# A change to a kernel

A Trainium2 kernel in raw Bass. Each change is traced through the code before it is run; then its result is given, and at the end why.

## The inputs

From the reference program:

~~~python
kernel_name = 'mk_adj_ffn_d4_adj_r2_86b6fa'
~~~

The reference program's inputs, by name, type and shape:

~~~text
x: float32 [1354, 256]
adj: float32 [1354, 1354]
L0_gnn_W: float32 [256, 256]
L0_gnn_b: float32 [256]
L0_ffn_Wg: float32 [256, 8]
L0_ffn_W1: float32 [8, 256, 512]
L0_ffn_b1: float32 [8, 512]
L0_ffn_W2: float32 [8, 512, 256]
L0_ffn_b2: float32 [8, 256]
L1_ffn_gate_w: float32 [8, 256]
L1_ffn_gate_b: float32 [8]
L1_ffn_sw1: float32 [2, 1024, 256]
L1_ffn_sb1: float32 [2, 1024]
L1_ffn_sw2: float32 [2, 256, 1024]
L1_ffn_sb2: float32 [2, 256]
L1_ffn_rw1: float32 [8, 1024, 256]
L1_ffn_rb1: float32 [8, 1024]
L1_ffn_rw2: float32 [8, 256, 1024]
L1_ffn_rb2: float32 [8, 256]
L2_gnn_W_node: float32 [256, 256]
L2_gnn_b_node: float32 [256]
L2_gnn_K: float32 [4, 256, 256]
L2_gnn_A_self: float32 [4, 256]
L2_gnn_A_neigh: float32 [4, 256]
L2_ffn_in_proj_w: float32 [1024, 256]
L2_ffn_conv_w: float32 [512, 1, 4]
L2_ffn_conv_b: float32 [512]
L2_ffn_x_proj_w: float32 [48, 512]
L2_ffn_dt_proj_w: float32 [512, 16]
L2_ffn_dt_proj_b: float32 [512]
L2_ffn_A_log: float32 [512, 16]
L2_ffn_D_skip: float32 [512]
L2_ffn_out_proj_w: float32 [256, 512]
L2_ffn_moe_w1: float32 [2, 512, 256]
L2_ffn_moe_b1: float32 [2, 512]
L2_ffn_moe_w2: float32 [2, 256, 512]
L2_ffn_moe_b2: float32 [2, 256]
L3_gnn_W_sa: float32 [256, 256]
L3_gnn_a_sa: float32 [1, 512]
L3_gnn_W_gcnb: float32 [256, 256]
L3_gnn_b_gcnb: float32 [256]
L3_gnn_Wa: float32 [1, 512]
L3_gnn_ba: float32 [1]
L3_gnn_Wb: float32 [1, 512]
L3_gnn_bb: float32 [1]
L3_ffn_Wr: float32 [256, 8]
L3_ffn_W1: float32 [8, 256, 1024]
L3_ffn_b1: float32 [8, 1024]
L3_ffn_W2: float32 [8, 1024, 256]
L3_ffn_b2: float32 [8, 256]
~~~

## The kernel

This version passes the check below. Parts that the changes do not touch are left out, as marked.

~~~python
from contextlib import ExitStack
# ... lines 2 to 7 stand in the diff
P = 128
N = 1354
D = 256
KD = D // P
NT = -(-N // P)
LAST = N - (NT - 1) * P
CW = 512
NC = -(-N // CW)
TPC = CW // P
XC = D + 4
# ... lines 18 to 26 left out
H_BANKS, Y_BANKS = 4, 2
CHUNK_W = [min(CW, N - c * CW) for c in range(NC)]
CHUNK_T = [range(c * TPC, min((c + 1) * TPC, NT)) for c in range(NC)]
def rows(t):
    return P if t < NT - 1 else LAST
FFN = {"f0": (8, 4), "f1": (10, 8), "f2": (2, 4), "f3": (8, 8)}
T_ITEMS = KD * NC
# ... lines 34 to 50 left out
H0, Y0 = {}, {}
_h = _y = 0
for _name, _nh, _ny in STAGES:
    H0[_name], Y0[_name] = _h, _y
# ... lines 55 to 60 stand in the diff
def build(nc, a, out):
    ctx = ExitStack()
# ... lines 63 to 82 stand in the diff
        bias0 = sb("bias0", [P, D])
        bias3 = sb("bias3", [P, D])
# ... lines 85 to 92 left out
        malog = sb("malog", [P, DB * DS])
        mA = sb("mA", [P, DB * DS])
# ... lines 95 to 100 stand in the diff
        gmx = sb("gmx", [P, NT])
        gsum = sb("gsum", [P, NT])
# ... lines 103 to 112 left out
        tmp = sb("tmp", [P, 2, D])
        xT3 = xT[:, :].rearrange("p (k n) -> p k n", k=KD)
# ... lines 115 to 136 stand in the diff
                        for i in range(3)]
        o += 3 * DB * MW
# ... lines 139 to 152 left out
        psH = [ctx.enter_context(nc.psum_tensor(f"psH{i}", [P, 512], F32)) for i in range(H_BANKS)]
        psY = [ctx.enter_context(nc.psum_tensor(f"psY{i}", [P, 512], F32)) for i in range(Y_BANKS)]
        psM = [ctx.enter_context(nc.psum_tensor(f"psM{i}", [P, 512], F32)) for i in range(2)]
        psB, psC = psY, psM
        x_in = sem("x_in")
        adj_in = [sem(f"adj_in{j}") for j in range(NT)]
        const_in = sem("const_in")
# ... lines 160 to 166 stand in the diff
        y_used = sem("y_used")
        chain = sem("chain")
# ... lines 169 to 174 left out
        b_added = sem("b_added")
# ... lines 176 to 204 left out
        block = ctx.enter_context(nc.Block())
        @block.sync
        def _(sp):
# ... lines 208 to 232 stand in the diff
            load_rest("f1")
            load_first("f2", "f1")
            load_first("f3", "f2")
            load_rest("f3")
            sp.wait_ge(y_used, Y_BANKS + Y_END)
            sp.dma_start(out[0:(NT - 1) * P, :].rearrange("(t p) d -> p t d", p=P), x[:, 0:NT - 1, :]).then_inc(out_done, DMA)
            sp.dma_start(out[(NT - 1) * P:N, :], x[0:LAST, NT - 1, :]).then_inc(out_done, DMA)
            sp.wait_ge(out_done, 2 * DMA)
        @block.gpsimd
        def _(pool):
            n_const = 0
            for dst, key in ((ident[:, :], "ident"), (ones[:, :], "ones"), (before[:, :], "before"), (wgate[:, :, :, :], "wgate"),
                             (bnode[:, :], "bnode"), (mcw[:, :, :], "mcw"), (mcb[:, :], "mcb"), (mdb[:, :], "mdb"),
                             (mds[:, :], "mds"), (malog[:, :], "malog")):
                pool.dma_start(dst, a[key]).then_inc(const_in, DMA)
                n_const += 1
            for dst, key, w in ((bias0[:, :], "bias0", D), (bias3[:, :], "bias3", D), (bgate[:, :], "bgate", 8), (bab[:, :], "bab", 2)):
                pool.dma_start(dst, a[key].broadcast_to([P, w])).then_inc(const_in, DMA)
                n_const += 1
            assert n_const == N_CONST
            pool.dma_start(g0w, a["g0w"]).then_inc(gw_in, DMA)
            pool.wait_ge(part_done, 1)
            pool.wait_ge(y_used, Y_BANKS + Y0["f0"])
# ... lines 256 to 270 stand in the diff
            pe.sem_inc(y_done, 1)
            pe.wait_ge(const_in, DMA * N_CONST)
            def transposes(src, stage, ln):
                pe.wait_ge(ln_out, LN[ln] + 1)
                i = H0[stage]
                for k in range(KD):
                    for c in range(NC):
                        pe.wait_ge(h_used, i + 1)
# ... lines 279 to 281 left out
                        last.then_inc(h_done, 1)
                        i += 1
                pe.wait_ge(h_used, H_BANKS + i)
            def gate_logits(stage):
                g = GATE[stage]
                for t in range(NT):
                    for k in range(KD):
                        last = nc.tensor.matmul(psM[0][:, t * 8:(t + 1) * 8], xT3[:, k, t * P:(t + 1) * P],
                                                wgate[:, g, k, :], start=(k == 0), stop=(k == KD - 1))
# ... lines 291 to 335 stand in the diff
                    for j in range(NT):
                        last = nc.tensor.matmul(psY[y % Y_BANKS][0:rows(t), 0:cols],
                                                src[0:rows(j), j, t * P - off:t * P - off + rows(t)],
                                                values[0:rows(j), j, 0:cols], start=(j == 0), stop=(j == NT - 1))
                    last.then_inc(y_done, 1)
                    y += 1
                return y
            def project(y, src3, w3, blocks, cols):
                for t in range(NT):
                    pe.wait_ge(y_used, y + 1)
# ... lines 346 to 348 left out
                    last.then_inc(y_done, 1)
# ... lines 350 to 353 left out
            for c in range(NC):
                pe.wait_ge(h_used, i + 1)
                for j in range(NT):
                    pe.wait_ge(adj_in[j], DMA)
                    last = nc.tensor.matmul(psH[i % H_BANKS][:, 0:CHUNK_W[c]], ones[:, :],
                                            adj3[:, j, c * CW:c * CW + CHUNK_W[c]], start=(j == 0), stop=(j == NT - 1))
                last.then_inc(h_done, 1)
                i += 1
            pe.wait_ge(gw_in, DMA)
# ... lines 363 to 370 left out
            for c in range(NC):
                pe.wait_ge(blk, c + 1)
                y = attend(y, CHUNK_T[c], block3[c % 2], c * CW, xn, D + 1)
            transposes(xn, "t_f1", "f1")
# ... lines 375 to 381 stand in the diff
                    pe.wait_ge(h_used, i + 1)
                    for k in range(KD):
                        last = nc.tensor.matmul(psH[i % H_BANKS][:, 0:CHUNK_W[c]], g2n[:, k, k2 * P:(k2 + 1) * P],
                                                xT3[:, k, c * CW:c * CW + CHUNK_W[c]], start=(k == 0), stop=(k == KD - 1))
                    last.then_inc(h_done, 1)
                    i += 1
            pe.wait_ge(h_used, H_BANKS + i)
# ... lines 389 to 395 left out
            pe.wait_ge(mw_in, 4 * DMA)
            i = H0["mamba_in"] + T_ITEMS
            for d in range(DB):
                for c in range(NC):
                    pe.wait_ge(h_used, i + 1)
# ... lines 401 to 448 left out
            pe.wait_ge(m_y, NC + 1)
            project(Y0["mamba_out"], xs, mwo, DB, D)
            transposes(xh, "t_f2", "f2")
            ffn("f2")
            transposes(xn, "g3", "g3")
            pe.wait_ge(gw_in, 8 * DMA)
            for k2 in range(KD):
                for k in range(KD):
                    last = nc.tensor.matmul(psM[0][:, 2 * k2:2 * k2 + 2], g3t[:, k, k2 * P:(k2 + 1) * P], g3a[:, k, :],
                                            start=(k == 0), stop=(k == KD - 1))
            last.then_inc(a_done, 1)
# ... lines 460 to 462 left out
            for c in range(NC):
                pe.wait_ge(h_used, i + 1)
# ... lines 465 to 467 left out
                last.then_inc(h_done, 1)
# ... lines 469 to 471 left out
            pe.wait_ge(adj_again, DMA)
# ... lines 473 to 480 left out
        def _(act):
            act.sem_inc(h_used, H_BANKS)
            n_own = [0]
            def own(ins):
                n_own[0] += 1
                ins.then_inc(act_chain, 1)
                act.wait_ge(act_chain, n_own[0])
            def ln_root(ln):
                act.wait_ge(ln_var, LN[ln] + 1)
                nc.scalar.activation(std[:, :], var[:, :], ACT.Sqrt).then_inc(ln_std, 1)
# ... lines 491 to 542 stand in the diff
            take_transposes("g2")
            i = H0["g2"] + T_ITEMS
# ... lines 545 to 576 left out
            with act.Fori(0, NC) as c:
                i = H0["mamba_scan"]
                act.wait_ge(m_y, c + 1)
                nc.scalar.activation(dbcc[:, :], dbc[:, bass.ds(c * MW, MW)], ACT.Copy).then_inc(m_dbc, 1)
                for d in range(DB):
                    act.wait_ge(h_done, c * (2 * DB) + (i + d + 1))
                    nc.scalar.activation(delta[:, d, :], psH[(i + d) % H_BANKS][:, 0:MW], ACT.Abs, bias=mdb[:, d:d + 1])\
                        .then_inc(act_chain, 1)
                    nc.scalar.activation(u[:, d, :], psH[(i + d) % H_BANKS][:, 0:MW], ACT.Relu, bias=mdb[:, d:d + 1])\
                        .then_inc(h_used, 1)
                act.wait_ge(act_chain, c * DB + (n_own[0] + DB))
                nc.scalar.activation(delta[:, :, :], delta[:, :, :], ACT.Exp, scale=-1.0).then_inc(sp_ready, 1)
                for d in range(DB):
                    act.wait_ge(h_done, c * (2 * DB) + (i + DB + d + 1))
                    nc.scalar.activation(zg[:, d, :], psH[(i + DB + d) % H_BANKS][:, 0:MW], ACT.Silu).then_inc(h_used, 1)
                act.wait_ge(m_chain, c * M_CHAIN + (len(LOG1P) + 1))
                for n in range(DS):
                    act.wait_ge(m_hc, c * DS + (n + 1))
                    for d in range(DB):
# ... lines 596 to 603 stand in the diff
            for c in range(NC):
                take(H0["g3"] + T_ITEMS + c, row[:, c * CW:c * CW + CHUNK_W[c]], CHUNK_W[c])
            for c in range(NC):
                act.wait_ge(blk_raw, NC + c + 1)
                b = block3[c % 2][:, :, 0:CHUNK_W[c]]
                nc.scalar.activation(b, b, ACT.Exp, scale=-1.0).then_inc(blk_exp, 1)
                if c == 1:
                    act.wait_ge(za_ready, 1)
                    nc.scalar.activation(sig[:, :, :], sig[:, :, :], ACT.Sigmoid).then_inc(za_sig, 1)
# ... lines 613 to 625 stand in the diff
            tt, ts, stt = nc.vector.tensor_tensor, nc.vector.tensor_scalar, nc.vector.scalar_tensor_tensor
            def own(ins):
                n_own[0] += 1
                ins.then_inc(chain, 1)
                dve.wait_ge(chain, n_own[0])
            def layernorm(src, dst, ln):
# ... lines 632 to 637 left out
                ts(var[:, :], mv[:, :, 1], EPS, None, ALU.add).then_inc(ln_var, 1)
                dve.wait_ge(ln_std, LN[ln] + 1)
                own(nc.vector.reciprocal(rstd[:, :], std[:, :]))
                for t in range(NT):
# ... lines 642 to 652 stand in the diff
                def per_token(v):
                    return v[:, :].unsqueeze(2).broadcast_to([P, NT, 8])
                if biased:
                    own(tt(lg[:, :, :], logits, wide(bgate[:, :], NT, 8), ALU.add))
                else:
                    own(nc.vector.tensor_copy(lg[:, :, :], logits))
                own(nc.vector.tensor_reduce(gmx[:, :], lg[:, :, :], AX_X, ALU.max))
                tt(lg[:, :, :], lg[:, :, :], per_token(gmx), ALU.subtract).then_inc(g_shift, 1)
                dve.wait_ge(g_exp, g + 1)
                own(nc.vector.tensor_reduce(gsum[:, :], pr[:, :, :], AX_X, ALU.add))
                own(nc.vector.reciprocal(gsum[:, :], gsum[:, :]))
                own(tt(pr[:, :, :], pr[:, :, :], per_token(gsum), ALU.mult))
                c0, c1 = (v.rearrange("p (t e f) -> p t e f", e=8, f=8) for v in cmp)
                pf = pr[:, :, :].unsqueeze(2).broadcast_to([P, NT, 8, 8])
                pe_ = pr[:, :, :].unsqueeze(3).broadcast_to([P, NT, 8, 8])
                tt(c0, pf, pe_, ALU.is_gt)
                own(tt(c1, pf, pe_, ALU.is_equal))
                c1f = cmp[1].rearrange("p (t e) -> p t e", e=64)
                own(tt(c1f, c1f, wide(before[:, :], NT, 64), ALU.mult))
                own(tt(cmp[0], cmp[0], cmp[1], ALU.add))
                own(nc.vector.tensor_reduce(rank[:, :, :], c0, AX_X, ALU.add))
                own(stt(gates[:, :, 0:8], rank[:, :, :], 2.0, pr[:, :, :], ALU.is_lt, ALU.mult))
                if renorm:
# ... lines 676 to 708 stand in the diff
            dve.wait_ge(const_in, DMA * N_CONST)
            dve.wait_ge(adj_in[0], DMA)
            ts(cnt, adj3[:, 0, :], 0.0, None, ALU.is_gt)
            own(nc.vector.tensor_copy(mxp, adj3[:, 0, :]))
            for j in range(1, NT):
                dve.wait_ge(adj_in[j], DMA)
                stt(cnt, adj3[:, j, :], 0.0, cnt, ALU.is_gt, ALU.add)
                own(tt(mxp[0:rows(j), :], mxp[0:rows(j), :], adj3[0:rows(j), j, :], ALU.max))
            dve.sem_inc(part_done, 1)
            own(nc.vector.memset(deg[:, :], 0.0))
            dve.wait_ge(h_used, H_BANKS + H0["g0"] + T_ITEMS + NC)
            for t in range(NT):
                r = rows(t)
                own(tt(dscr[0:r, 0:r], rsum[0:r, t * P:t * P + r], ident[0:r, 0:r], ALU.mult))
                own(nc.vector.tensor_reduce(deg[0:r, t:t + 1], dscr[0:r, 0:r], AX_X, ALU.add))
            ts(dinv[:, :], deg[:, :], 1e-35, None, ALU.max).then_inc(deg_max, 1)
# ... lines 725 to 728 left out
            for t in range(NT):
                dve.wait_ge(y_done, y + 2)
                ts(V3[0:rows(t), t, 0:D], psY[y % Y_BANKS][0:rows(t), 0:D], dinv[0:rows(t), t:t + 1], None, ALU.mult).then_inc(y_used, 1)
                y += 1
            dve.wait_ge(y_used, Y_BANKS + y)
            dve.sem_inc(v_ready, 1)
            for t in range(NT):
                r = rows(t)
                dve.wait_ge(y_done, y + 2)
                stt(tmp[0:r, t % 2, :], psY[y % Y_BANKS][0:r, 0:D], dinv[0:r, t:t + 1], bias0[0:r, :], ALU.mult, ALU.add).then_inc(y_used, 1)
                y += 1
                dve.wait_ge(y_used, Y_BANKS + y)
# ... lines 741 to 750 stand in the diff
            own(nc.vector.reciprocal(nB, nB))
            def block1(c):
# ... lines 753 to 755 left out
                tt(b, b, av, ALU.add).then_inc(blk, 1)
            def take1(c):
                for t in CHUNK_T[c]:
                    r, y = rows(t), Y0["g1"] + t
                    dve.wait_ge(y_done, y + 2)
                    own(nc.vector.reciprocal(rc[0:r, 0, 0:1], psY[y % Y_BANKS][0:r, D:D + 1]))
                    stt(x[0:r, t, :], psY[y % Y_BANKS][0:r, 0:D], rc[0:r, 0, 0:1], x[0:r, t, :], ALU.mult, ALU.add).then_inc(y_used, 1)
                    dve.wait_ge(y_used, Y_BANKS + y + 1)
            block1(0)
            block1(1)
            take1(0)
            block1(2)
# ... lines 768 to 774 stand in the diff
            dve.wait_ge(gw_in, 3 * DMA)
            own(tt(g2k[:, 0], g2k[:, 0], g2k[:, 1], ALU.add))
            own(tt(g2k[:, 0], g2k[:, 0], g2k[:, 2], ALU.add))
            own(tt(g2k[:, 0], g2k[:, 0], g2k[:, 3], ALU.add))
            ts(g2k[:, 0], g2k[:, 0], 0.25, None, ALU.mult).then_inc(kmean, 1)
            own(ts(row[:, 0:N], row[:, 0:N], -1.0, 1.0, ALU.mult, ALU.add))
            own(ts(row[:, 0:N], row[:, 0:N], NEG, None, ALU.mult))
            def block2(c):
                b, w = block3[c % 2][:, :, 0:CHUNK_W[c]], CHUNK_W[c]
                own(ts(b, adj3[:, :, c * CW:c * CW + w], -1.0, 1.0, ALU.mult, ALU.add))
                stt(b, b, NEG, wide(row[:, c * CW:c * CW + w], NT, w), ALU.mult, ALU.subtract).then_inc(blk_raw, 1)
            def take2(c):
                for t in CHUNK_T[c]:
                    r, y = rows(t), Y0["g2"] + NT + t
                    dve.wait_ge(y_done, y + 2)
                    own(nc.vector.reciprocal(rc[0:r, 0, 0:1], psY[y % Y_BANKS][0:r, D:D + 1]))
                    ts(tmp[0:r, 0, :], psY[y % Y_BANKS][0:r, 0:D], rc[0:r, 0, 0:1], 0.0, ALU.mult, ALU.max).then_inc(y_used, 1)
                    dve.wait_ge(y_used, Y_BANKS + y + 1)
# ... lines 793 to 825 left out
            with dve.Fori(0, NC) as c:
# ... lines 827 to 837 left out
                for n in range(DS):
# ... lines 839 to 848 left out
                    tt(hC[n % 2], hS, wide(psC[n % 2][:, 0:MW], DB, MW), ALU.mult).then_inc(m_hc, 1)
                dve.wait_ge(m_acc, c * DS + DS)
                for d in range(DB):
                    last = stt(dBx[:, d, :], xs[:, d, bass.ds(c * MW, MW)], mds[:, d:d + 1],
                               psH[(H0["mamba_scan"] + d) % H_BANKS][:, 0:MW], ALU.mult, ALU.add)
                mown(last)
                tt(xs[:, :, bass.ds(c * MW, MW)], dBx, zg[:, :, :], ALU.mult).then_inc(m_y, 1)
                assert m[0] == M_CHAIN
            for t in range(NT):
                r, y = rows(t), Y0["mamba_out"] + t
                dve.wait_ge(y_done, y + 2)
                tt(xh[0:r, t, :], psY[y % Y_BANKS][0:r, 0:D], xh[0:r, t, :], ALU.add).then_inc(y_used, 1)
            all_taken("f2")
# ... lines 862 to 870 stand in the diff
            for t in range(NT):
                dve.wait_ge(y_done, y + 2)
                nc.vector.tensor_copy(V3[0:rows(t), t, 0:D + 2], psY[y % Y_BANKS][0:rows(t), 0:D + 2]).then_inc(y_used, 1)
                y += 1
            for t in range(NT):
                r = rows(t)
                dve.wait_ge(y_done, y + 2)
                nc.vector.tensor_copy(xn[0:r, t, 0:D], psY[y % Y_BANKS][0:r, 0:D])
                nc.vector.tensor_copy(xn[0:r, t, D + 1:XC], psY[y % Y_BANKS][0:r, D + 1:XC]).then_inc(y_used, 1)
                y += 1
            dve.wait_ge(y_used, Y_BANKS + y)
            dve.sem_inc(v_ready, 1)
            dve.wait_ge(h_used, H_BANKS + H0["g3"] + T_ITEMS + NC)
            dve.wait_ge(adj_again, DMA)
            def block3_(c):
                b, w = block3[c % 2][:, :, 0:CHUNK_W[c]], CHUNK_W[c]
                own(tt(b, wide(row[:, c * CW:c * CW + w], NT, w), xn[:, :, D + 1:D + 2].broadcast_to([P, NT, w]), ALU.add))
                stt(b, b, 0.01, b, ALU.mult, ALU.max).then_inc(blk_raw, 1)
# ... lines 889 to 899 left out
            def take_a(c):
                for t in CHUNK_T[c]:
                    r, y = rows(t), ya + NT + t
                    dve.wait_ge(y_done, y + 2)
# ... lines 904 to 907 left out
                    stt(XB[0:r, t, :], psY[y % Y_BANKS][0:r, 0:D], rc[0:r, t % 2, 0:1], XB[0:r, t, :], ALU.mult, ALU.add).then_inc(y_used, 1)
# ... lines 909 to 914 left out
            dve.wait_ge(y_used, Y_BANKS + ya + NT)
            own(tt(sig[:, :, :], sig[:, :, :], wide(bab[:, :], NT, 2), ALU.add))
            dve.sem_inc(za_ready, 1)
            mask3(1)
            dve.wait_ge(za_sig, 1)
            take_a(0)
            block3_(2)
            mask3(2)
            take_a(1)
            take_a(2)
            dve.wait_ge(y_used, Y_BANKS + Y0["t_f3"])
            dve.sem_inc(fin_ready, 1)
            dve.wait_ge(fin_sig, 1)
# ... lines 928 to 934 stand in the diff
         -0.13674769705756462, 0.07836166802050314, -0.02958850739350184, 0.005253457797072649)
M_CHAIN = len(LOG1P) + 2 + 2 * DS + 1
def kernel(**inputs):
# ... lines 938 to 944 left out
    def experts(w):
# ... lines 946 to 954 left out
    g3sa = i["L3_gnn_W_sa"]
# ... lines 956 to 959 left out
        "before": np.tile(np.tril(np.ones((8, 8), f), -1).reshape(1, 64), (P, 1)),
# ... lines 961 to 993 left out
~~~

## The check

Each version is built for the chip and then run in the instruction-level simulator with its race detector on. The run must end, and the outputs must be finite and agree with the reference within bounds. A version can fail by a data race, a semaphore race, a deadlock, NaN or inf, wrong values, a read of memory that it has not written, or a refusal by the build. The simulator fills memory that was never written with NaN and refuses most reads of bytes that still belong to an earlier tile. The race detector takes semaphore waits and drains, with what follows from them, as order. Queue order serves between TensorE's matmuls and transposes, except in the row-tile case below; on another engine it does not order a compute instruction's write after an earlier compute instruction's read, whatever the distance. It also counts as data races, when nothing orders them, two engines on one PSUM bank and 32-partition quadrant, reads included; two matmuls from different row tiles of one tiling mode into one bank and quadrant; and two Pool instructions in which different Q7 cores both read or both write the same 16 partitions, the cores being counted from each operand's start partition. A wait on an engine's compute instruction covers its earlier compute instructions. Most reads of SBUF or PSUM bytes last written under another tensor's name are refused, padding included.

## Change 1, to the kernel above

~~~diff
--- before.py
+++ after.py
@@ -2,6 +2,7 @@
 import concourse.bass as bass
 from concourse import mybir
 F32 = mybir.dt.float32
+F16 = mybir.dt.float16
 ALU = mybir.AluOpType
 ACT = mybir.ActivationFunctionType
 AX_X = mybir.AxisListType.X
@@ -55,6 +56,15 @@
     _h, _y = _h + _nh, _y + _ny
 Y_END = _y
 LOADS0 = {"f0": 0, "f1": 8, "f2": 18, "f3": 20}
+XS, WS, HS = 256.0, 256.0, 64.0
+PIECE = 1024
+PIECES = {k: 2 * fb * KD * P // PIECE for k, (_, fb) in FFN.items()}
+PIECE0, ITEM0 = {}, {}
+_p = _i = 0
+for _name, (_e, _fb) in FFN.items():
+    PIECE0[_name], ITEM0[_name] = _p, _i
+    _p, _i = _p + _e * PIECES[_name], _i + _e * NC * _fb
+X_SPLIT0 = {"f0": 0, "f1": 1, "f2": 2, "f3": 3}
 LN = {n: i for i, n in enumerate(["g0", "f0", "g1", "f1", "g2", "m_a", "m_b", "f2", "g3", "f3"])}
 GATE = {"f0": 0, "f1": 1, "f3": 2}
 DMA = 16
@@ -63,20 +73,22 @@
     with ctx:
         def sb(name, shape):
             return ctx.enter_context(nc.sbuf_tensor(name, shape, F32))
+        def sb16(name, shape):
+            return ctx.enter_context(nc.sbuf_tensor(name, shape, F16))
         def sem(name):
             return ctx.enter_context(nc.semaphore(name))
         x = sb("x", [P, NT, D])
         xn = sb("xn", [P, NT, XC])
         xT = sb("xT", [P, KD * NT * P])
         adjT = sb("adjT", [P, NT * N])
-        w1 = sb("w1", [P, 2, KD * 1024])
-        w2 = sb("w2", [P, 2, 8 * D])
+        wparts = sb16("wparts", [P, 2, 2, 2, 8 * D])
+        stage = sb("stage", [P, 2, PIECE])
         b1 = sb("b1", [P, 2, 8])
         b2 = sb("b2", [P, 2, D])
         work = sb("work", [P, 2 * NT * CW])
         V = sb("V", [P, NT * XC])
         row = sb("row", [P, MN])
-        gw = sb("gw", [P, 10 * D])
+        gw = sb("gw", [P, KD * D])
         ident = sb("ident", [P, P])
         ones = sb("ones", [P, P])
         before = sb("before", [P, 64])
@@ -95,6 +107,7 @@
         carry = sb("carry", [P, DB * DS])
         dbcc = sb("dbcc", [48, MW])
         gates = sb("gates", [P, NT, 10])
+        gates_s = sb("gates_s", [P, NT, 10])
         lg = sb("lg", [P, NT, 8])
         pr = sb("pr", [P, NT, 8])
         rank = sb("rank", [P, NT, 8])
@@ -115,22 +128,26 @@
         adj3 = adjT[:, :].rearrange("p (j n) -> p j n", j=NT)
         V3 = V[:, :].rearrange("p (j n) -> p j n", j=NT)
         block3 = [work[:, h * NT * CW:(h + 1) * NT * CW].rearrange("p (j n) -> p j n", j=NT) for h in range(2)]
-        hT = [work[:, h * 8 * CW:(h + 1) * 8 * CW].rearrange("p (f n) -> p f n", f=8) for h in range(2)]
+        hT = {fb: [[work[:, h * fb * CW:(h + 1) * fb * CW].bitcast(F16)[:, q * fb * CW:(q + 1) * fb * CW]
+                    .rearrange("p (f n) -> p f n", f=fb) for q in range(2)] for h in range(2)] for fb in (4, 8)}
+        x16 = [work[:, 8192:8192 + KD * NT * P].bitcast(F16)[:, q * KD * NT * P:(q + 1) * KD * NT * P]
+               .rearrange("p (k n) -> p k n", k=KD) for q in range(2)]
+        hraw = xn[:, :, :].rearrange("p t n -> p (t n)")[:, 0:4 * CW].rearrange("p (r n) -> p r n", r=4)
         cnt = work[:, 4096:4096 + N]
-        hT4 = [work[:, h * 4 * CW:(h + 1) * 4 * CW].rearrange("p (f n) -> p f n", f=4) for h in range(2)]
         mxp = work[:, 4096 + N:4096 + 2 * N]
         rsum = work[:, 4096 + 2 * N:4096 + 3 * N]
-        cmp = [work[:, 8192 + 704 * i:8192 + 704 * (i + 1)] for i in range(2)]
+        cmp = [V[:, N + 704 * i:N + 704 * (i + 1)] for i in range(2)]
         nB = V[:, 0:N]
         dscr = tmp[:, 0, 0:P]
         g0w = gw[:, 0:KD * D].rearrange("p (k n) -> p k n", k=KD)
         g2n = gw[:, 0:KD * D].rearrange("p (k n) -> p k n", k=KD)
-        g2k = gw[:, KD * D:5 * KD * D].rearrange("p (h k n) -> p h k n", h=4, k=KD)
-        g3r = gw[:, 0:KD * XC].rearrange("p (k n) -> p k n", k=KD)
-        g3l = gw[:, 520:520 + KD * XC].rearrange("p (k n) -> p k n", k=KD)
-        g3t = gw[:, 1040:1040 + KD * D].rearrange("p (k n) -> p k n", k=KD)
-        g3a = gw[:, 1552:1552 + 4].rearrange("p (k n) -> p k n", k=KD)
-        uT3 = block3[1][:, 0:KD * 3, :].rearrange("p (k c) n -> p k (c n)", k=KD)
+        spare = block3[1].rearrange("p j n -> p (j n)")
+        g2k = spare[:, 3072:3072 + 4 * KD * D].rearrange("p (h k n) -> p h k n", h=4, k=KD)
+        g3r = spare[:, 0:KD * XC].rearrange("p (k n) -> p k n", k=KD)
+        g3l = spare[:, 520:520 + KD * XC].rearrange("p (k n) -> p k n", k=KD)
+        g3t = spare[:, 1040:1040 + KD * D].rearrange("p (k n) -> p k n", k=KD)
+        g3a = spare[:, 1552:1552 + 4].rearrange("p (k n) -> p k n", k=KD)
+        uT3 = spare[:, 0:3072].rearrange("p (k n) -> p k n", k=KD)
         xs = adjT[:, 0:DB * MN].rearrange("p (d n) -> p d n", d=DB)
         o = DB * MN
         delta, u, zg = [adjT[:, o + i * DB * MW:o + (i + 1) * DB * MW].rearrange("p (d n) -> p d n", d=DB)
@@ -160,7 +177,14 @@
         gw_in = sem("gw_in")
         mw_in = sem("mw_in")
         adj_again = sem("adj_again")
-        w_in = [sem(f"w_in{s}") for s in range(2)]
+        b_in = [sem(f"b_in{s}") for s in range(2)]
+        st_in = [sem(f"st_in{s}") for s in range(2)]
+        w_hi = sem("w_hi")
+        w_split = sem("w_split")
+        x_hi = sem("x_hi")
+        x_split = sem("x_split")
+        h_hi = sem("h_hi")
+        h_split = sem("h_split")
         h_done = sem("h_done")
         h_used = sem("h_used")
         y_done = sem("y_done")
@@ -208,25 +232,28 @@
             sp.dma_start(x[:, :, :], a["x"]).then_inc(x_in, DMA)
             for j in range(NT):
                 sp.dma_start(adj3[:, j, :], a["adj"][:, j, :]).then_inc(adj_in[j], DMA)
-            def load_expert(stage, e, slot):
-                _, fb = FFN[stage]
-                k = stage[1]
-                sp.dma_start(w1[:, slot, 0:KD * fb * P], a[f"w1_{k}"][bass.ds(e, 1)].rearrange("a p f -> (a p) f")).then_inc(w_in[slot], DMA)
-                sp.dma_start(w2[:, slot, 0:fb * D], a[f"w2_{k}"][bass.ds(e, 1)].rearrange("a p f -> (a p) f")).then_inc(w_in[slot], DMA)
-                sp.dma_start(b1[:, slot, 0:fb], a[f"b1_{k}"][bass.ds(e, 1)].rearrange("a p f -> (a p) f")).then_inc(w_in[slot], DMA)
-                sp.dma_start(b2[:, slot, :], a[f"b2_{k}"][bass.ds(e, 1)].broadcast_to([P, D])).then_inc(w_in[slot], DMA)
-            def load_first(stage, before_stage):
+            def load_expert(stage_, e, slot, q):
+                k, n = stage_[1], PIECES[stage_]
+                fb = FFN[stage_][1]
+                sp.dma_start(b1[:, slot, 0:fb], a[f"b1_{k}"][bass.ds(e, 1)].rearrange("a p f -> (a p) f")).then_inc(b_in[slot], DMA)
+                sp.dma_start(b2[:, slot, :], a[f"b2_{k}"][bass.ds(e, 1)].broadcast_to([P, D])).then_inc(b_in[slot], DMA)
+                for i in range(n):
+                    w = a[f"w{1 + i // (n // 2)}_{k}"][bass.ds(e, 1)].rearrange("a p f -> (a p) f")
+                    o_ = i % (n // 2) * PIECE
+                    sp.wait_ge(w_split, q + (i + 1))
+                    sp.dma_start(stage[:, i % 2, :], w[:, o_:o_ + PIECE]).then_inc(st_in[i % 2], DMA)
+            def load_first(stage_, before_stage):
                 for s in range(2):
                     if before_stage:
                         n = FFN[before_stage][0]
                         sp.wait_ge(y_used, Y_BANKS + Y0[before_stage] + NT * (n - 1 + s))
-                    load_expert(stage, s, s)
-            def load_rest(stage):
-                n = FFN[stage][0]
+                    load_expert(stage_, s, s, PIECE0[stage_] + s * PIECES[stage_])
+            def load_rest(stage_):
+                n = FFN[stage_][0]
                 with sp.Fori(1, n // 2) as pair:
                     for s in range(2):
-                        sp.wait_ge(y_used, pair * 2 * NT + (Y_BANKS + Y0[stage] + NT * (s - 1)))
-                        load_expert(stage, pair * 2 + s, s)
+                        sp.wait_ge(y_used, pair * 2 * NT + (Y_BANKS + Y0[stage_] + NT * (s - 1)))
+                        load_expert(stage_, pair * 2 + s, s, pair * (2 * PIECES[stage_]) + (PIECE0[stage_] + s * PIECES[stage_]))
             load_first("f0", None)
             load_rest("f0")
             load_first("f1", "f0")
@@ -256,15 +283,17 @@
             pool.partition_all_reduce(nB, cnt, P, bass.bass_isa.ReduceOp.add).then_inc(all_done, 1)
             pool.partition_all_reduce(row[:, 0:N], mxp, P, bass.bass_isa.ReduceOp.max).then_inc(all_done, 1)
             pool.dma_start(g2n, a["g2n"]).then_inc(gw_in, DMA)
+            pool.wait_ge(y_used, Y_BANKS + Y0["g2"])
             pool.dma_start(g2k, a["g2k"]).then_inc(gw_in, DMA)
             pool.wait_ge(blk_exp, NC)
             for dst, key in ((mwin, "mwin"), (mwx, "mwx"), (mwdt, "mwdt"), (mwo, "mwo")):
                 pool.dma_start(dst, a[key]).then_inc(mw_in, DMA)
-            for dst, key in ((g3r[:, :, 0:D], "g3sa"), (g3r[:, :, D + 2:D + 4], "g3x"), (g3l[:, :, 0:D + 2], "g3l"),
-                             (g3t, "g3t"), (g3a, "g3a")):
-                pool.dma_start(dst, a[key]).then_inc(gw_in, DMA)
             pool.wait_ge(y_used, Y_BANKS + Y0["f2"])
             pool.dma_start(adjT[:, :], a["adj"].rearrange("p j n -> p (j n)")).then_inc(adj_again, DMA)
+            pool.wait_ge(y_used, Y_BANKS + Y0["g3"])
+            for dst, key in ((g3t, "g3t"), (g3a, "g3a"), (g3l[:, :, 0:D + 2], "g3l"), (g3r[:, :, 0:D], "g3sa"),
+                             (g3r[:, :, D + 2:D + 4], "g3x")):
+                pool.dma_start(dst, a[key]).then_inc(gw_in, DMA)
             pool.wait_ge(adj_again, DMA)
         @block.tensor
         def _(pe):
@@ -291,45 +320,46 @@
                 last.then_inc(g_done, 1)
             def ffn(stage):
                 experts, fb = FFN[stage]
-                hbuf = hT4 if fb == 4 else hT
-                h0, y0 = H0[stage], Y0[stage]
-                per_h, per_y = 2 * NC * fb, 2 * NT
+                h0, y0, i0 = H0[stage], Y0[stage], ITEM0[stage]
+                per_h, per_y, per_w = 2 * NC * fb, 2 * NT, 2 * PIECES[stage]
+                parts = ((0, 0), (0, 1), (1, 0))
+                pe.wait_ge(x_split, X_SPLIT0[stage] + 1)
                 def body(pair):
                     def hidden(s, c):
-                        w = w1[:, s, 0:KD * fb * P].rearrange("p (k f) -> p k f", k=KD)
                         for f in range(fb):
                             i = (s * NC + c) * fb + f
                             pe.wait_ge(h_used, pair * per_h + (h0 + i + 1))
                             for k in range(KD):
-                                last = nc.tensor.matmul(psH[(h0 + i) % H_BANKS][:, 0:CHUNK_W[c]],
-                                                        w[:, k, f * P:(f + 1) * P],
-                                                        xT3[:, k, c * CW:c * CW + CHUNK_W[c]],
-                                                        start=(k == 0), stop=(k == KD - 1))
+                                for wq, xq in parts:
+                                    last = nc.tensor.matmul(psH[(h0 + i) % H_BANKS][:, 0:CHUNK_W[c]],
+                                                            wparts[:, s, 0, wq, (k * fb + f) * P:(k * fb + f + 1) * P],
+                                                            x16[xq][:, k, c * CW:c * CW + CHUNK_W[c]],
+                                                            start=(k == wq == xq == 0), stop=(k == KD - 1 and wq == 1))
                             last.then_inc(h_done, 1)
                     def output(s, c):
-                        w = w2[:, s, 0:fb * D].rearrange("p (f n) -> p f n", f=fb)
-                        pe.wait_ge(h_used, pair * per_h + (H_BANKS + h0 + (s * NC + c + 1) * fb))
+                        pe.wait_ge(h_split, pair * (per_h // 2) + (2 + (i0 + (s * NC + c + 1) * fb) // 2))
                         for n, t in enumerate(CHUNK_T[c]):
                             i = s * NT + t
                             pe.wait_ge(y_used, pair * per_y + (y0 + i + 1))
                             for f in range(fb):
-                                last = nc.tensor.matmul(psY[(y0 + i) % Y_BANKS][0:rows(t), 0:D],
-                                                        hbuf[(s * NC + c) % 2][:, f, n * P:n * P + rows(t)],
-                                                        w[:, f, :], start=(f == 0), stop=(f == fb - 1))
+                                for hq, wq in parts:
+                                    last = nc.tensor.matmul(psY[(y0 + i) % Y_BANKS][0:rows(t), 0:D],
+                                                            hT[fb][(s * NC + c) % 2][hq][:, f, n * P:n * P + rows(t)],
+                                                            wparts[:, s, 1, wq, f * D:(f + 1) * D],
+                                                            start=(f == hq == wq == 0), stop=(f == fb - 1 and hq == 1))
                             last.then_inc(y_done, 1)
                     order = [(s, c) for s in range(2) for c in range(NC)]
                     for n, (s, c) in enumerate(order):
                         if c == 0:
-                            pe.wait_ge(w_in[s], pair * (4 * DMA) + 4 * DMA * (LOADS0[stage] // 2 + 1))
+                            pe.wait_ge(w_split, pair * per_w + (2 + PIECE0[stage] + (s + 1) * PIECES[stage]))
                         hidden(s, c)
                         if n:
                             output(*order[n - 1])
                     output(*order[-1])
-                if experts == 2:
-                    body(0)
-                else:
-                    with pe.Fori(0, experts // 2) as pair:
+                if experts > 2:
+                    with pe.Fori(0, experts // 2 - 1) as pair:
                         body(pair)
+                body(experts // 2 - 1)
             def attend(y, tiles, src, off, values, cols):
                 for t in tiles:
                     pe.wait_ge(y_used, y + 1)
@@ -375,7 +405,7 @@
             gate_logits("f1")
             ffn("f1")
             transposes(xn, "g2", "g2")
-            pe.wait_ge(gw_in, 3 * DMA)
+            pe.wait_ge(gw_in, 2 * DMA)
             i = H0["g2"] + T_ITEMS
             for k2 in range(KD):
                 for c in range(NC):
@@ -491,52 +521,67 @@
             def take(i, dst, width, func=ACT.Copy, rows_=P, **kw):
                 act.wait_ge(h_done, i + 1)
                 nc.scalar.activation(dst, psH[i % H_BANKS][0:rows_, 0:width], func, **kw).then_inc(h_used, 1)
-            def take_transposes(stage):
+            def take_transposes(stage, split=False):
                 i = H0[stage]
                 for k in range(KD):
                     for c in range(NC):
                         w = len(CHUNK_T[c]) * P
+                        if split:
+                            act.wait_ge(h_done, i + 1)
+                            last = nc.scalar.activation(x16[0][:, k, c * CW:c * CW + w], psH[i % H_BANKS][:, 0:w], ACT.Copy, scale=XS)
+                            last.then_inc(x_hi, 1)
                         take(i, xT3[:, k, c * CW:c * CW + w], w)
                         i += 1
+            def weights_hi(stage_, pair, e, i):
+                n = PIECES[stage_]
+                q = PIECE0[stage_] + e * n + i
+                act.wait_ge(st_in[i % 2], pair * (n * DMA) + (q // 2 + 1) * DMA)
+                dst = wparts[:, e % 2, i // (n // 2), 0, i % (n // 2) * PIECE:(i % (n // 2) + 1) * PIECE]
+                nc.scalar.activation(dst, stage[:, i % 2, :], ACT.Copy, scale=WS).then_inc(w_hi, 1)
+            def first_weights_hi(stage_):
+                for i in range(PIECES[stage_]):
+                    weights_hi(stage_, 0, 0, i)
             def gate_exp(stage, scale):
                 act.wait_ge(g_shift, GATE[stage] + 1)
                 nc.scalar.activation(pr[:, :, :], lg[:, :, :], ACT.Exp, scale=scale).then_inc(g_exp, 1)
-            def ffn(stage, func):
-                experts, fb = FFN[stage]
-                hbuf = hT4 if fb == 4 else hT
-                h0, y0 = H0[stage], Y0[stage]
-                def body(pair):
-                    tiles = 0
+            def ffn(stage_, func):
+                experts, fb = FFN[stage_]
+                h0, i0 = H0[stage_], ITEM0[stage_]
+                def body(pair, last_pair):
                     for s in range(2):
-                        act.wait_ge(w_in[s], pair * (4 * DMA) + 4 * DMA * (LOADS0[stage] // 2 + 1))
+                        act.wait_ge(b_in[s], pair * (2 * DMA) + 2 * DMA * (LOADS0[stage_] // 2 + 1))
                         for c in range(NC):
-                            act.wait_ge(y_done, pair * (2 * NT) + (1 + y0 + tiles - len(CHUNK_T[(c - 1) % NC])))
-                            tiles += len(CHUNK_T[c])
                             for f in range(fb):
-                                i = h0 + (s * NC + c) * fb + f
-                                act.wait_ge(h_done, pair * (2 * NC * fb) + (i + 1))
-                                nc.scalar.activation(hbuf[(s * NC + c) % 2][:, f, 0:CHUNK_W[c]], psH[i % H_BANKS][:, 0:CHUNK_W[c]],
-                                                     func, bias=b1[:, s, f:f + 1]).then_inc(h_used, 1)
-                if experts == 2:
-                    body(0)
-                else:
-                    with act.Fori(0, experts // 2) as pair:
-                        body(pair)
+                                i = (s * NC + c) * fb + f
+                                if f % 2 == 0:
+                                    act.wait_ge(h_split, pair * (NC * fb) + ((i0 + i) // 2 + 1))
+                                act.wait_ge(h_done, pair * (2 * NC * fb) + (h0 + i + 1))
+                                nc.scalar.activation(hraw[:, (i0 + i) % 4, 0:CHUNK_W[c]], psH[(h0 + i) % H_BANKS][:, 0:CHUNK_W[c]],
+                                                     func, bias=b1[:, s, f:f + 1], scale=1.0 / (XS * WS)).then_inc(h_used, 1)
+                            if c == 1 and not (s == 1 and last_pair):
+                                for i in range(PIECES[stage_]):
+                                    weights_hi(stage_, pair, s + 1, i)
+                if experts > 2:
+                    with act.Fori(0, experts // 2 - 1) as pair:
+                        body(pair, False)
+                body(experts // 2 - 1, True)
             ln_root("g0")
             take_transposes("g0")
             for c in range(NC):
                 take(H0["g0"] + T_ITEMS + c, rsum[:, c * CW:c * CW + CHUNK_W[c]], CHUNK_W[c])
             act.wait_ge(deg_max, 1)
             nc.scalar.activation(dsq[:, :], dinv[:, :], ACT.Sqrt).then_inc(deg_root, 1)
+            first_weights_hi("f0")
             ln_root("f0")
-            take_transposes("t_f0")
+            take_transposes("t_f0", split=True)
             gate_exp("f0", 1.0)
             ffn("f0", ACT.Gelu_apprx_tanh)
             act.wait_ge(all_done, 1)
             nc.scalar.activation(nB, nB, ACT.Sqrt).then_inc(cnt_root, 1)
             ln_root("g1")
+            first_weights_hi("f1")
             ln_root("f1")
-            take_transposes("t_f1")
+            take_transposes("t_f1", split=True)
             gate_exp("f1", 1.0)
             ffn("f1", ACT.Gelu)
             ln_root("g2")
@@ -596,8 +641,9 @@
                         last = nc.scalar.activation(dA[n % 2][:, d, :], delta[:, d, :], ACT.Exp, scale=mA3[:, n, d:d + 1])
                     last.then_inc(m_dA, 1)
             n_own[0] += NC * DB
+            first_weights_hi("f2")
             ln_root("f2")
-            take_transposes("t_f2")
+            take_transposes("t_f2", split=True)
             ffn("f2", ACT.Relu)
             ln_root("g3")
             take_transposes("g3")
@@ -613,13 +659,16 @@
             act.wait_ge(fin_ready, 1)
             nc.scalar.activation(XB[:, 0:NT - 1, :], XB[:, 0:NT - 1, :], ACT.Sigmoid)
             nc.scalar.activation(XB[0:LAST, NT - 1, :], XB[0:LAST, NT - 1, :], ACT.Sigmoid).then_inc(fin_sig, 1)
+            first_weights_hi("f3")
             ln_root("f3")
-            take_transposes("t_f3")
+            take_transposes("t_f3", split=True)
             gate_exp("f3", 1.0 / 2.5)
             ffn("f3", ACT.Gelu_apprx_tanh)
         @block.vector
         def _(dve):
             dve.sem_inc(y_used, Y_BANKS)
+            dve.sem_inc(w_split, 2)
+            dve.sem_inc(h_split, 2)
             dve.sem_inc(m_y, 1)
             dve.sem_inc(m_hc, 2)
             n_own = [0]
@@ -642,11 +691,23 @@
                     last = ts(dst[:, t, 0:D], src[:, t, 0:D], mv[:, t, 0:1], rstd[:, t:t + 1], ALU.subtract, ALU.mult)
                 last.then_inc(ln_out, 1)
                 dve.wait_ge(ln_out, LN[ln] + 1)
+            def weights_lo(stage_, pair, e, i):
+                n = PIECES[stage_]
+                dve.wait_ge(w_hi, pair * (2 * n) + (PIECE0[stage_] + e * n + i + 1))
+                hi, lo = (wparts[:, e % 2, i // (n // 2), q, i % (n // 2) * PIECE:(i % (n // 2) + 1) * PIECE] for q in range(2))
+                stt(lo, stage[:, i % 2, :], WS, hi, ALU.mult, ALU.subtract).then_inc(w_split, 1)
+            def first_weights_lo(stage_):
+                for i in range(PIECES[stage_]):
+                    weights_lo(stage_, 0, 0, i)
+            def split_x(stage_):
+                dve.wait_ge(x_hi, T_ITEMS * (X_SPLIT0[stage_] + 1))
+                dve.wait_ge(h_used, H_BANKS + H0["t_" + stage_] + T_ITEMS)
+                stt(x16[1], xT3, XS, x16[0], ALU.mult, ALU.subtract).then_inc(x_split, 1)
             def all_taken(stage):
                 dve.wait_ge(y_used, Y_BANKS + Y0[stage])
             def wide(ap, n, w):
                 return ap.unsqueeze(1).broadcast_to([P, n, w])
-            def gating(stage, biased, shared, renorm):
+            def gating(stage, biased, renorm):
                 g = GATE[stage]
                 dve.wait_ge(g_done, g + 1)
                 logits = psM[0][:, 0:NT * 8].rearrange("p (t e) -> p t e", e=8)
@@ -676,33 +737,51 @@
                     own(nc.vector.tensor_reduce(gsum[:, :], gates[:, :, 0:8], AX_X, ALU.add))
                     own(nc.vector.reciprocal(gsum[:, :], gsum[:, :]))
                     own(tt(gates[:, :, 0:8], gates[:, :, 0:8], per_token(gsum), ALU.mult))
-                if shared:
-                    own(nc.vector.memset(gates[:, :, 8:10], 1.0))
-            n_bias = {"f0": 0, "f1": 8, "f2": 18, "f3": 20}
-            def ffn(stage):
-                experts, _ = FFN[stage]
-                y0 = Y0[stage]
-                def body(pair):
-                    for s in range(2):
-                        def gate(t):
-                            e = s if isinstance(pair, int) else pair * 2 + s
-                            return gates[0:rows(t), t, bass.ds(e, 1)]
-                        dve.wait_ge(w_in[s], pair * (4 * DMA) + 4 * DMA * (LOADS0[stage] // 2 + 1))
+            def ffn(stage_):
+                experts, fb = FFN[stage_]
+                y0, h0, i0 = Y0[stage_], H0[stage_], ITEM0[stage_]
+                own(ts(gates_s[:, :, :], gates[:, :, :], 1.0 / (HS * WS), None, ALU.mult))
+                def body(pair, last_pair):
+                    def gate(g, s, t):
+                        return g[0:rows(t), t, bass.ds(pair * 2 + s, 1)]
+                    def split(s, c):
+                        w = CHUNK_W[c]
+                        for f in range(0, fb, 2):
+                            i = (s * NC + c) * fb + f
+                            raw = hraw[:, (i0 + i) % 4:(i0 + i) % 4 + 2, 0:w]
+                            hi, lo = (hT[fb][(s * NC + c) % 2][q][:, f:f + 2, 0:w] for q in range(2))
+                            dve.wait_ge(h_used, pair * (2 * NC * fb) + (H_BANKS + h0 + i + 2))
+                            ts(hi, raw, HS, None, ALU.mult).then_inc(h_hi, 1)
+                            dve.wait_ge(h_hi, pair * (NC * fb) + ((i0 + i) // 2 + 1))
+                            stt(lo, raw, HS, hi, ALU.mult, ALU.subtract).then_inc(h_split, 1)
+                    def add_bias(s):
+                        dve.wait_ge(b_in[s], pair * (2 * DMA) + 2 * DMA * (LOADS0[stage_] // 2 + 1))
                         dve.wait_ge(y_used, pair * (2 * NT) + (Y_BANKS + y0 + s * NT))
                         for t in range(NT):
-                            last = stt(x[0:rows(t), t, :], b2[0:rows(t), s, :], gate(t), x[0:rows(t), t, :], ALU.mult, ALU.add)
+                            last = stt(x[0:rows(t), t, :], b2[0:rows(t), s, :], gate(gates, s, t), x[0:rows(t), t, :], ALU.mult, ALU.add)
                         last.then_inc(b_added, 1)
-                        dve.wait_ge(b_added, pair * 2 + (n_bias[stage] + s + 1))
-                        for t in range(NT):
+                        dve.wait_ge(b_added, pair * 2 + (LOADS0[stage_] + s + 1))
+                    def add_output(s, c):
+                        if c == 0:
+                            add_bias(s)
+                        for n, t in enumerate(CHUNK_T[c]):
                             i = y0 + s * NT + t
                             dve.wait_ge(y_done, pair * (2 * NT) + (i + 2))
-                            stt(x[0:rows(t), t, :], psY[i % Y_BANKS][0:rows(t), 0:D], gate(t), x[0:rows(t), t, :],
+                            stt(x[0:rows(t), t, :], psY[i % Y_BANKS][0:rows(t), 0:D], gate(gates_s, s, t), x[0:rows(t), t, :],
                                 ALU.mult, ALU.add).then_inc(y_used, 1)
-                if experts == 2:
-                    body(0)
-                else:
-                    with dve.Fori(0, experts // 2) as pair:
-                        body(pair)
+                            if c == 0 and n < PIECES[stage_] and not (s == 1 and last_pair):
+                                weights_lo(stage_, pair, s + 1, n)
+                    order = [(s, c) for s in range(2) for c in range(NC)]
+                    for n, (s, c) in enumerate(order):
+                        split(s, c)
+                        if n:
+                            add_output(*order[n - 1])
+                    add_output(*order[-1])
+                if experts > 2:
+                    with dve.Fori(0, experts // 2 - 1) as pair:
+                        body(pair, False)
+                body(experts // 2 - 1, True)
+            nc.vector.memset(gates[:, :, :], 1.0)
             own(nc.vector.memset(xn[:, :, D:XC], 1.0))
             dve.wait_ge(x_in, DMA)
             layernorm(x, xn, "g0")
@@ -741,10 +820,13 @@
                 last = stt(x[0:r, t, :], tmp[0:r, t % 2, :], 0.0, x[0:r, t, :], ALU.max, ALU.add)
             own(last)
             layernorm(x, xn, "f0")
-            gating("f0", False, False, False)
+            first_weights_lo("f0")
+            split_x("f0")
+            gating("f0", False, False)
             ffn("f0")
             all_taken("g1")
             layernorm(x, xn, "g1")
+            own(nc.vector.memset(xn[:, :, D:XC], 1.0))
             dve.wait_ge(all_done, 2)
             dve.wait_ge(cnt_root, 1)
             own(ts(nB, nB, 1e-12, None, ALU.max))
@@ -768,7 +850,9 @@
             take1(1)
             take1(2)
             layernorm(x, xn, "f1")
-            gating("f1", True, True, False)
+            first_weights_lo("f1")
+            split_x("f1")
+            gating("f1", True, False)
             ffn("f1")
             all_taken("g2")
             layernorm(x, xn, "g2")
@@ -862,9 +946,12 @@
             layernorm(xh, xh, "f2")
             own(nc.vector.memset(gates[:, :, 0:2], 0.5))
             own(tt(x[:, :, :], x[:, :, :], xn[:, :, 0:D], ALU.add))
+            first_weights_lo("f2")
+            split_x("f2")
             ffn("f2")
             all_taken("g3")
             layernorm(x, xn, "g3")
+            own(nc.vector.memset(xn[:, :, D:XC], 1.0))
             dve.wait_ge(a_done, 1)
             nc.vector.tensor_copy(g3r[:, :, D:D + 2], psM[0][:, 0:4].rearrange("p (k n) -> p k n", k=KD)).then_inc(a_used, 1)
             y = Y0["g3"]
@@ -928,7 +1015,9 @@
             tt(x[:, 0:NT - 1, :], x[:, 0:NT - 1, :], XB[:, 0:NT - 1, :], ALU.add)
             own(tt(x[0:LAST, NT - 1, :], x[0:LAST, NT - 1, :], XB[0:LAST, NT - 1, :], ALU.add))
             layernorm(x, xn, "f3")
-            gating("f3", False, False, True)
+            first_weights_lo("f3")
+            split_x("f3")
+            gating("f3", False, True)
             ffn("f3")
 N_CONST = 14
 LOG1P = (1.0, -0.4999950151678741, 0.33319271342508366, -0.24844369892516138, 0.1911143108072622,
~~~

### Trace

1. The hunks in order.
 - An F16 name is added, with the scales XS, WS, HS and the tables PIECES, PIECE0, ITEM0, X_SPLIT0.
 - w1 and w2 become fp16 `wparts` plus fp32 `stage` (two 1024-column slots). gw shrinks and gates_s is new.
 - Views: hT is split into fp16 halves, x16 sits at work 8192, hraw lies over xn, and cmp moves to V. g2k, g3* and uT3 go into `spare` (work from 5632).
 - Semaphores: w_in gives way to b_in, st_in, w_hi, w_split, x_hi, x_split, h_hi, h_split.
 - SP loads weights piece by piece. Pool delays g2k and the g3 loads.
 - PE issues three fp16 products per term and peels the last pair.
 - PE's g2 wait falls to `2 * DMA`.
 - ACT gets weights_hi, first_weights_hi, split transposes and hraw output.
 - DVE gets weights_lo, split_x and split, a reordered ffn, and extra memsets of xn columns D:XC.

2. Sizes. PIECES = 2·fb·2·128/1024 gives f0 2, f1 4, f2 2, f3 4. PIECE0 is 0, 16, 56, 60. For fb=8, hT spans work 0..8192, two fp16 halves of 4096 elements per buffer. For fb=4 it spans 0..4096. x16 spans 8192..11008 of 11264. cmp ends at V column 1354+1408 = 2762 of 2860. hraw takes 2048 of xn's 2860 columns. All fit.

3. Space. Removed: 16384 (w1) + 16384 (w2) + 8192 (gw) = 40960 bytes. Added: 32768 (wparts) + 8192 (stage) + 440 (gates_s) = 41400. Growth is 440 bytes; the total cannot be formed from the printed lines.

4. Operand legality. The matmuls have fp16 on both sides and fp32 PSUM output. fp16 is written only to SBUF. `start=(k == wq == xq == 0)` holds on the first of six products, and `wq == 1` at k=KD-1 on the last. Nothing illegal appears.

5. Does f0 overwrite live data? Pool reads cnt and mxp at work 4096..6804 during f0, while hT for fb=4 stops at 4096 and x16 starts at 8192. Pool writes nB in V 0..1354, and cmp starts at 1354. cmp's writes follow the g0 takes, hence PE's reads of V. hraw overwrites xn only after `act.wait_ge(h_done, ...)` for hidden items, which follow PE's transposes of xn. No clash.

6. The f0 hidden ring. ACT waits h_split ≥ (i0+i)//2+1, with 2 given at the start. Items 0 and 2 pass at 1 and 2. Item 4 needs 3, so pair 0 of hraw must be split before its slots are reused. DVE's `dve.wait_ge(h_used, ... + i + 2)` covers both raw items. hT buffer n%2 is rewritten in split(n), after add_output(n-2) has seen y_done for its matmuls. PE waits 2+(items through this chunk)/2, i.e. every split of the chunk. This closes.

7. f0 weight pieces. SP waits `w_split >= q + (i + 1)`: pieces 0 and 1 need 1 and 2, both met by the initial 2. ACT's `first_weights_hi("f0")` needs only those two, so it finishes alone. Expert 1 has q=2: piece 2 needs 3, met once piece 0 is split. In the body, DVE splits next-expert pieces in `add_output(s, 0)`, and ACT makes hi parts after its c=1 items. DVE's split(s,1) precedes add_output(s,0), and its inputs precede ACT's weights_hi, so neither blocks the other. Expert 2 (slot 0) loads after y_used shows expert 0 taken; the middle pair behaves alike. The last pair skips s=1. f0 splits 8·2 = 16 pieces, so w_split stands at 18.

8. f1's first expert has n=4, twice the number of stage slots. SP's `load_first("f1", "f0")` uses q=16. Piece 16 needs w_split ≥ 17 and piece 17 needs 18, both met. Piece 18 needs ≥ 19, which only a split of piece 16 supplies. ACT's order is:
 `ln_root("g1")`, `first_weights_hi("f1")`, `ln_root("f1")`.
 Can ACT leave first_weights_hi before any f1 split?
 - i=0: q=16, st_in[0] ≥ (8+1)·16 = 144. Loaded.
 - i=1: q=17, st_in[1] ≥ 144. Loaded.
 - i=2: q=18, st_in[0] ≥ (9+1)·16 = 160. That DMA has not been issued, because SP waits for 19.
 ACT therefore stops at i=2, before `ln_root("f1")`.

9. Who splits piece 16? DVE's first_weights_lo("f1"), in the printed order:
 `layernorm(x, xn, "f1")`
 `first_weights_lo("f1")`.
 Inside layernorm stands `dve.wait_ge(ln_std, LN[ln] + 1)`, LN["f1"]=3, so ln_std ≥ 4. That increment comes only from `nc.scalar.activation(std[:, :], var[:, :], ACT.Sqrt).then_inc(ln_std, 1)` in ln_root("f1"), behind ACT's blocked wait. The cycle is ACT (st_in) → SP (w_split 19) → DVE (ln_std 4) → ACT.

10. Could another increment break it? w_split is raised only by `dve.sem_inc(w_split, 2)` and weights_lo. The f0 body splits only f0 pieces and skips s=1 of the last pair, so 18 is exact. st_in comes only from SP. No timing escapes this. first_weights_hi("f3") also precedes ln_root("f3") with n=4, so f3 repeats the pattern. f2 has n=2 and does not.

11. gw_in. Pool issues g2n, then g2k after y_used reaches Y0["g2"], with no wait on g2n. PE then waits `gw_in >= 2 * DMA`. Of the increments past g0w's 16, some may be g2k's while g2n is unfinished. The Trainium skill, in its DMA page on why a DMA increments by 16, warns that two in-flight DMAs sharing a semaphore can let such a wait pass early. This is a genuine semaphore-race suspicion, but g2k is issued only after f1's outputs are taken, which step 9 never reaches.

12. xn ones columns. hraw destroys columns D:XC of the early tiles. The memset returns after g1's and g3's layernorms, ahead of attend on xn. V's ones column for g2 is set in left-out lines, and this too comes after the hang.

13. Weighing. f0 traces cleanly. The first certain fault is the three-way wait before f1, on every schedule. The gw_in race lies behind it. The forecast is a deadlock, with ACT waiting for the third piece of f1's first expert.

Verdict before the run: it deadlocks (chance of passing: 3 in 100).

### Result

The version deadlocked.

~~~text
DeadlockException: Deadlock detected!
simulate(): machine quiescent with 29 timeline(s) still parked — deadlock:
  core 0 I-10023: parked on SemWait { wait: SyncWait { sync_type: semaphore, id: 132, ant_name: Some("ln_std"), wait_mode: sem_ge_imm, wait_value: Some(4), wait_reg: None }, receive_overhead_ns: 7 }
  core 0 I-149: parked on SemWait { wait: SyncWait { sync_type: semaphore, id: 121, ant_name: Some("w_split"), wait_mode: sem_ge_imm, wait_value: Some(19), wait_reg: None }, receive_overhead_ns: 0 }
  core 0 I-1926: parked on SemWait { wait: SyncWait { sync_type: semaphore, id: 133, ant_name: Some("ln_out"), wait_mode: sem_ge_imm, wait_value: Some(4), wait_reg: None }, receive_overhead_ns: 12 }
  core 0 I-404: parked on SemWait { wait: SyncWait { sync_type: semaphore, id: 129, ant_name: Some("y_used"), wait_mode: sem_ge_imm, wait_value: Some(233), wait_reg: None }, receive_overhead_ns: 8 }
[cut]
~~~

## Trying a fix

Steps 8 and 9 found this: `w_split` 19 is SP's wait, `ln_std` 4 DVE's, `ln_out` 4 PE's. Running `ln_root` first breaks the ring, in f3 too. Step 11's unordered g2k increment gets a Pool wait for g2n. The message is cut.

~~~diff
--- before.py
+++ after.py
@@ -285,4 +285,5 @@
             pool.dma_start(g2n, a["g2n"]).then_inc(gw_in, DMA)
             pool.wait_ge(y_used, Y_BANKS + Y0["g2"])
+            pool.wait_ge(gw_in, 2 * DMA)
             pool.dma_start(g2k, a["g2k"]).then_inc(gw_in, DMA)
             pool.wait_ge(blk_exp, NC)
@@ -580,6 +581,6 @@
             nc.scalar.activation(nB, nB, ACT.Sqrt).then_inc(cnt_root, 1)
             ln_root("g1")
+            ln_root("f1")
             first_weights_hi("f1")
-            ln_root("f1")
             take_transposes("t_f1", split=True)
             gate_exp("f1", 1.0)
@@ -660,6 +661,6 @@
             nc.scalar.activation(XB[:, 0:NT - 1, :], XB[:, 0:NT - 1, :], ACT.Sigmoid)
             nc.scalar.activation(XB[0:LAST, NT - 1, :], XB[0:LAST, NT - 1, :], ACT.Sigmoid).then_inc(fin_sig, 1)
+            ln_root("f3")
             first_weights_hi("f3")
-            ln_root("f3")
             take_transposes("t_f3", split=True)
             gate_exp("f3", 1.0 / 2.5)
~~~

ACT now delivers `ln_std` before it waits for the third piece, so DVE leaves layernorm and splits pieces 16 and 17, which lets SP load 18 and 19. Pool's wait orders g2k's increment after the two that PE counts. No count or space changes. What remains is a fault behind f1, above all in the moved views `spare`, `cmp` and `hraw`, whose other users partly stand in left-out lines. Chance of passing: 74 in 100.

The patched version passed the check.

The run confirms that the patched version ends with right values and without a reported race. Swapping the calls cures the cycle in f1 and f3. It gives up the `first_weights_hi` copies of two pieces ahead of `ln_root` there. Pool's `pool.wait_ge(gw_in, 2 * DMA)` delays g2k until g2n has landed; no run tested that line alone, so its need is argued, not proven. The patched version was not run on a chip.

## Why change 1 failed

The rule comes from the code: `stage` has two slots, and a slot is reloaded only after DVE has split its piece. ACT must therefore not take more than two pieces of an expert ahead of a handshake that DVE needs first. Before the change, whole experts went into `w1` and `w2`, and no engine had to free a slot within one expert.

A chip would hang too (not run), since these are real semaphore waits in a cycle, and the Trainium skill's page on debugging hangs lists unsatisfiable waits as a cause.

The trace in hindsight. The forecast was right: steps 8 to 10 decide the case and hold. DVE's wait for `ln_std` 4 and SP's wait for `w_split` 19 show that f0 runs through. ACT's own wait is not among the printed lines of the cut message; that it stands in f1's `first_weights_hi` follows from those two waits and the code.

Step 11's doubt about `gw_in` was not reached by the failing run. In the patched version g2k is issued after a wait that counts g0w and g2n, so its increment comes after the two that PE's `2 * DMA` counts. Step 12 rested in part on left-out lines for V's ones column, and step 3 could form no total; the patched version passed with both as they were.

To carry over. When loads are cut into pieces through a small ring of staging slots, count the pieces one engine takes in a row before another handshake with the engine that frees the slots. More pieces than slots, with the freeing placed behind that handshake, is a cycle.
